# A change to a kernel

A Trainium2 kernel in raw Bass. Each change is traced through the code before it is run; then its result is given, and at the end why.

## The inputs

From the reference program:

~~~python
kernel_name = 'mk_prb_d1_jaxref_r8_d39e0a'
_drawn_inputs = setup_inputs
def setup_inputs(seed: int=0):
    np.random.seed(seed)
    _w = jnp.asarray
    def _L0_attn_setup():
        import jax, jax.numpy as jnp
        import numpy as np
        NUM_BUCKETS = 63
        def _rp_bucket(N):
            rel = jnp.arange(N)[None, :] - jnp.arange(N)[:, None]
            half = NUM_BUCKETS // 2
            return (jnp.clip(rel, -half, half) + half).astype(jnp.int32)
        key = jax.random.key(seed)
        ks = jax.random.split(key, 7)
        B, N, C, H = (4, 128, 128, 16)
        hd = C // H
        g = lambda k, shp, sc: jax.random.normal(k, shp, jnp.float32) * sc
        return {'x': g(ks[0], (B, N, C), 1.0), 'w_qkv': g(ks[1], (3 * C, C), C ** (-0.5)), 'w_proj': g(ks[2], (C, C), C ** (-0.5)), 'b_proj': jnp.zeros((C,), jnp.float32), 'rpe_q_table': g(ks[3], (H, hd, NUM_BUCKETS), 0.02), 'rpe_k_table': g(ks[4], (H, hd, NUM_BUCKETS), 0.02), 'rpe_v_table': g(ks[5], (H, NUM_BUCKETS, hd), 0.02)}
    _L0_attn_in = _L0_attn_setup()
    def _L0_ffn_setup():
        import jax, jax.numpy as jnp
        import numpy as np
        E = 64
        K = 6
        CAP = 64
        ROUTE_SCALE = 1.0
        key = jax.random.key(seed)
        ks = jax.random.split(key, 9)
        B, S, D, I = (2, 128, 128, 88)
        SI = 2 * I
        s = 0.02
        return {'x': jax.random.normal(ks[0], (B, S, D), jnp.float32), 'gate_w': jax.random.normal(ks[1], (E, D), jnp.float32) * s, 'gate_b': jnp.zeros((E,), jnp.float32), 'w1': jax.random.normal(ks[2], (E, I, D), jnp.float32) * s, 'w2': jax.random.normal(ks[3], (E, D, I), jnp.float32) * s, 'w3': jax.random.normal(ks[4], (E, I, D), jnp.float32) * s, 'ws1': jax.random.normal(ks[5], (SI, D), jnp.float32) * s, 'ws2': jax.random.normal(ks[6], (D, SI), jnp.float32) * s, 'ws3': jax.random.normal(ks[7], (SI, D), jnp.float32) * s}
    _L0_ffn_in = _L0_ffn_setup()
    _d = {'L0_attn_x': _L0_attn_in['x'], 'L0_attn_w_qkv': _L0_attn_in['w_qkv'], 'L0_attn_w_proj': _L0_attn_in['w_proj'], 'L0_attn_b_proj': _L0_attn_in['b_proj'], 'L0_attn_rpe_q_table': _L0_attn_in['rpe_q_table'], 'L0_attn_rpe_k_table': _L0_attn_in['rpe_k_table'], 'L0_attn_rpe_v_table': _L0_attn_in['rpe_v_table'], 'L0_ffn_gate_w': _L0_ffn_in['gate_w'], 'L0_ffn_gate_b': _L0_ffn_in['gate_b'], 'L0_ffn_w1': _L0_ffn_in['w1'], 'L0_ffn_w2': _L0_ffn_in['w2'], 'L0_ffn_w3': _L0_ffn_in['w3'], 'L0_ffn_ws1': _L0_ffn_in['ws1'], 'L0_ffn_ws2': _L0_ffn_in['ws2'], 'L0_ffn_ws3': _L0_ffn_in['ws3']}
    _x0 = _d['L0_attn_x']
    _d['L0_attn_x'] = jax.random.normal(jax.random.fold_in(jax.random.key(seed), 1), (4, 1024, 128), dtype=_x0.dtype)
    del _x0
    return _d
def setup_inputs(seed=0):
    import zlib
    import numpy as np
    out = dict(_drawn_inputs(seed))
    spreads = {'L0_attn_b_proj': (0.0, 0.367), 'L0_ffn_gate_b': (0.0, 0.8)}
    factors = {'L0_attn_rpe_q_table': 39.96,
     'L0_attn_rpe_k_table': 64.0,
     'L0_attn_rpe_v_table': 16.493,
     'L0_ffn_gate_w': 8.0,
     'L0_ffn_w1': 8.0,
     'L0_ffn_w2': 8.0,
     'L0_ffn_w3': 8.0,
     'L0_ffn_ws1': 8.0,
     'L0_ffn_ws2': 8.0,
     'L0_ffn_ws3': 8.0}
    for name, (base, spread) in spreads.items():
        noise = np.random.default_rng([zlib.crc32(name.encode()), seed]).standard_normal(out[name].shape)
        drawn = base * np.exp(spread * noise) if base else spread * noise
        out[name] = jnp.asarray(drawn.astype(out[name].dtype))
    for name, factor in factors.items():
        out[name] = (out[name] * factor).astype(out[name].dtype)
    return out
~~~

## The kernel

This version passes the check below. Parts that the changes do not touch are left out, as marked.

~~~python
from contextlib import ExitStack
import concourse.bass as bass
from concourse import mybir
F32 = mybir.dt.float32
BF16 = mybir.dt.bfloat16
I32 = mybir.dt.int32
ALU = mybir.AluOpType
ACT = mybir.ActivationFunctionType
AX = mybir.AxisListType
P = 128
COMBOS = 6
K_PART = [0, 0, 1, 1, 0, 2]
Q_PART = [0, 1, 0, 1, 2, 0]
TILE = 32
# ... lines 15 to 19 left out
ROW_M = 64
ROW_L = 73
ROW_K = 73
ROWS = 79
FAR = ROWS - ROW_M
# ... lines 25 to 28 left out
BIG = 1.0e30
def wait(eng, sem, value):
    if not isinstance(value, int) or value > 0:
        eng.wait_ge(sem, value)
# ... lines 33 to 44 left out
def program(nc, x, wqkvg, w_proj, b_proj, rk_far, rq_far, rk_dist, rq_dist, rv_rows, rv_far,
            gate_b, w13, w2, ws1, ws3, ws2, ident_c, tri_c, kconst_c, vmask_c, slot_c, out):
    B, N, C = x.shape
    T = B * N
    NB = T // P
    G = T // 512
    H = 16
    HD = C // H
    HEADS = B * H
    NJ = N // P
    E = gate_b.shape[1]
    I = w13.shape[3]
# ... lines 57 to 59 left out
    TOPK, CAP = 6, 64
    hm = 30
    ctx = ExitStack()
    with ctx:
        def sb(name, shape, dt=F32):
            return ctx.enter_context(nc.sbuf_tensor(name, shape, dt))
        def sem(name):
            return ctx.enter_context(nc.semaphore(name))
        def dram(name, shape, dt=F32):
# ... lines 69 to 76 stand in the diff
        aj_d = dram("aj_d", [N, P])
        xb_d = dram("xb_d", [E * CAP, C])
        yb_d = dram("yb_d", [E * CAP, C])
        X = sb("X", [P, NB, C])
        XNA = sb("XNA", [P, NB, C])
        VR = sb("VR", [P, B, H, NJ, HD])
        ON = sb("ON", [P, NB, C])
        TV = sb("TV", [P, H, VARS, HD])
        PT = sb("PT", [P, TILE + NJ * N + TILE])
        accm = sb("accm", [P, 2, N])
        Qs = sb("Qs", [ROWS, 4, N], BF16)
        Ks = sb("Ks", [ROWS, 4, N], BF16)
# ... lines 89 to 91 left out
        dq_e = sb("dq_e", [P, N])
        dq_s = sb("dq_s", [P, N])
        aj_e = sb("aj_e", [P, NJ, P])
# ... lines 95 to 103 left out
        ident = sb("ident", [P, P])
# ... lines 105 to 108 left out
        idx = sb("idx", [P, NB, 8], I32)
        wts = sb("wts", [P, TOPK, NB])
# ... lines 111 to 116 stand in the diff
                n *= s
            w = n if dt == F32 else n // 2
            a = t[:, at:at + w]
            if dt != F32:
                a = a.bitcast(dt)
            names = " ".join("abcd"[:len(shape) - 1])
# ... lines 123 to 161 stand in the diff
        wq_s, at = cut(WTf, at, [P, 3 * C + E])
        ws1_s, at = cut(WTf, at, [P, 2 * I])
        ws3_s, at = cut(WTf, at, [P, 2 * I])
        ws2_s, at = cut(WTf, at, [P, 2, C])
        bp_s, at = cut(WTf, at, [P, C])
        cqk, at = cut(WTf, at, [P, 2, 2 * H])
        st6, at = cut(WTf, at, [P, NB, 6])
        mean, at = cut(WTf, at, [P, NB])
        rstd, at = cut(WTf, at, [P, NB])
        tmpn, at = cut(WTf, at, [P, 2, NB])
        assert at <= 3072
        ygf = yg[:, :, :].rearrange("p a b -> p (a b)")
        at = 0
        gb_s, at = cut(ygf, at, [P, E])
        slot_s, at = cut(ygf, at, [P, E])
        trib, at = cut(ygf, at, [P, P], BF16)
        oneb, at = cut(ygf, at, [P, P], BF16)
# ... lines 179 to 188 stand in the diff
        tprt, _ = cut(ew2[:, :], 0, [P, 3, 2, P], BF16)
        W13 = [t[:, 0:8 * I].rearrange("p (m w i) -> p m w i", w=2, i=I) for t in (ew, ygf)]
# ... lines 191 to 194 left out
        EG = [dq_e[0:I, 256 * p:256 * p + 256] for p in range(2)]
        EY = [aj_e[0:CAP, 4 * p:4 * p + 4, :] for p in range(2)]
# ... lines 197 to 209 stand in the diff
        sh_psum, sh_silu, sh_ready, z_psum, z_added = (
            sem("sh_psum"), sem("sh_silu"), sem("sh_ready"), sem("z_psum"), sem("z_added"))
        c_psum, cf_ready, cqk_scaled = sem("c_psum"), sem("cf_ready"), sem("cqk_scaled")
# ... lines 213 to 221 stand in the diff
            sem("s1_ready"), sem("s1_read"), sem("s2_ready"), sem("s2_read"))
        accT_psum, mparts_ready, mrow_psum, mrow_ready = (
            sem("accT_psum"), sem("mparts_ready"), sem("mrow_psum"), sem("mrow_ready"))
        dq_psum, dq_copied, dq_out, dq_in = sem("dq_psum"), sem("dq_copied"), sem("dq_out"), sem("dq_in")
        aj_psum, aj_copied, aj_out = sem("aj_psum"), sem("aj_copied"), sem("aj_out")
        win_in, toe_in, toe_out = [sem("win_in0"), sem("win_in1")], sem("toe_in"), sem("toe_out")
        y_psum, ym_ready = sem("y_psum"), sem("ym_ready")
# ... lines 229 to 247 left out
        def turns(eng, count, body):
            for g in range(2):
                body(g, g % 2, 0)
            with eng.Fori(1, count // 2 - 1) as k:
                for p in range(2):
# ... lines 253 to 258 stand in the diff
            early = G * (HEADS - H) // HEADS
            return {(HEADS, 10): range(0, early // 2), (HEADS + 1, 0): range(early // 2, early),
                    (None, None): range(early, G)}.get((h, s), ())
        def load_rows(eng, e, p, done=None):
            eng.dma_start(XB[p], xb_d[bass.ds(e * 4 * CAP, 4 * CAP), :].rearrange("(a p) c -> p a c", p=P)).then_inc(done or xb_in[p], 16)
        def load_w13(eng, e, p, done=None):
            eng.dma_start(W13[p].rearrange("p m w i -> p (m w i)"),
                          w13[:, bass.ds(e * 4, 4), :, :].rearrange("p m w i -> p (m w i)")).then_inc(done or ew_in[p], 16)
        def load_w2(eng, e, p, done=None):
            eng.dma_start(W2[p][0:I, :, :], w2[:, bass.ds(e * 4, 4), :]).then_inc(done or w2_in[p], 16)
        def batch_of(h):
            b = h // H
            return b if isinstance(h, int) else nc.s_assert_within(
# ... lines 272 to 281 stand in the diff
            def parts_out(dst, src, part, sem_):
                for n in range(0, COMBOS, 2):
# ... lines 284 to 287 left out
                    sp.dma_start(dst[:, n:n + 2, :], view).then_inc(sem_, 16)
# ... lines 289 to 308 left out
            sp.wait_ge(zero_set, 1)
            sp.wait_ge(tv_ready, 1)
            edge = (REACH - DIST) // 2
            for lo, n, src in ((0, edge, Z[0:edge, 0:C]), (edge, DIST, Ym[0:DIST, 0:C]), (edge + DIST, edge, Ym[0:edge, C:2 * C])):
                sp.dma_start(toe_d[:, lo:lo + n, :].rearrange("h m d -> m h d"),
# ... lines 314 to 332 stand in the diff
                parts_out(q_stack[:, :, tok], QP[p], Q_PART, stacks_out[p])
                sp.wait_ge(k_cut, g + 1)
# ... lines 335 to 351 stand in the diff
                b, hh = batch_of(h), h % H
# ... lines 353 to 362 stand in the diff
            def shear(s, J0, J1, t):
                return rows(t, (P * J0 + TILE * s) * P + TILE - 1,
# ... lines 365 to 372 left out
            def iteration(i, c, peeled):
# ... lines 374 to 380 left out
                if on(2):
                    sp.wait_ge(dq_out, 16 * (h + 3))
                    wait(sp, aj_psum, 2 * h + 4)
                    sp.dma_start(dq_s[:, :], rows(dq_d, 1, [[DROW + 1, P], [1, N]])).then_inc(dq_in, 16)
                if on(-1):
                    window_in(h - 1, 1)
# ... lines 387 to 392 stand in the diff
                        sp.wait_ge(wt_in[(c + 1) % 4], 64 * (i + (c + 1) // 4 + 1))
                    sp.dma_start(aj_d.rearrange("(a p) n -> p a n", p=P), aj_e[:, :, :]).then_inc(aj_out, 16)
# ... lines 395 to 432 left out
            for g in range(G):
                sp.wait_ge(pj_add, g + 1)
                sp.dma_start(ov[:, g * 4:g * 4 + 4, :], X[:, g * 4:g * 4 + 4, :]).then_inc(stored, 16)
            sp.wait_ge(stored, 16 * G)
        @block.gpsimd
# ... lines 438 to 446 stand in the diff
                pool.memset(Vst[:, J, :, :, :], 1.0)
            pool.memset(zcol[:, :], 0.0).then_inc(zcol_set, 1)
            pool.sem_inc(pads_set, 1)
            pool.wait_ge(zcol_set, 1)
# ... lines 451 to 479 stand in the diff
            load_w2(pool, 0, 0, turn0_in)
# ... lines 481 to 501 left out
        def _(pe):
            def mm(o, l, r, start=True, stop=True):
                return pe.matmul(o, l, r, start=start, stop=stop, skip_group_check=True)
            pe.sem_inc(fin_psum, 1)
            pe.wait_ge(tabs_in, 48)
            def transposes(g):
# ... lines 508 to 514 stand in the diff
                for q in range(4):
# ... lines 516 to 519 left out
            def group(g, p, k2):
                XTp = XT[:, p, :]
                pe.wait_ge(xt_ready, g + 1)
                wait(pe, cf_ready, g)
                mm(PS[:, 1, :], wq_s[:, 0:C], XTp).then_inc(qk_psum, 1)
                wait(pe, vg_copied, g)
                for q in range(4):
                    ins = mm(PS[:, 3 + q // 2, (q % 2) * 192:(q % 2) * 192 + 192], XT[:, p, q * P:(q + 1) * P],
                             wq_s[:, 2 * C:3 * C + E], start=q % 2 == 0)
                ins.then_inc(vg_psum, 1)
                if not isinstance(g, int) or g > 0:
                    shared_out(g - 1)
                mm(PS[:, 2, :], wq_s[:, C:2 * C], XTp).then_inc(qk_psum, 1)
                mm(PS[0:I, 5, :], ws1_s[:, 0:I], XTp)
                mm(PS[0:I, 6, :], ws3_s[:, 0:I], XTp).then_inc(sh_psum, 1)
                mm(PS[0:I, 7, :], ws1_s[:, I:2 * I], XTp)
                pe.wait_ge(kf_ready, g + 1)
                mm(PS[0:I, 2, :], ws3_s[:, I:2 * I], XTp).then_inc(sh_psum, 1)
                if after(g, G):
                    transposes(g + 1)
                pe.wait_ge(qf_ready, g + 1)
                mm(PS[0:32, 1, :], cqk[:, 0, :], QF)
                mm(PS[32:64, 1, :], cqk[:, 1, :], KF).then_inc(c_psum, 1)
            transposes(0)
            pe.wait_ge(w_in, 16 * 14)
            for v in range(2):
                mm(PS[:, 6, v * P:(v + 1) * P], vm_s[:, v * P:(v + 1) * P], rvf_s, start=v == 0)
            ins = mm(PS[:, 7, 0:C], rev_s[0:DIST, :], rvr_s)
# ... lines 548 to 563 stand in the diff
                    t = 4 * J + s
                    w = span(TILE * (t - 1), TILE * (t + 2), half)
# ... lines 566 to 637 left out
            def misc_free(h, *which):
                for s, v, *per in which:
                    most = HEADS
                    wait(pe, s, (per[0] if per else 1) * (v if not isinstance(v, int) else min(v, most)))
            def project(groups, heads):
# ... lines 643 to 650 left out
                for g in groups:
# ... lines 652 to 655 left out
                    for q in range(4):
                        ins = mm(PS[:, 2 + g % 2, q * P:(q + 1) * P], accm[:, g % 2, q * P:(q + 1) * P], wp[:, :], start=q == 0)
                    ins.then_inc(pj_y, 1)
# ... lines 659 to 665 stand in the diff
                        unit(i, c + 1, s, 0)
# ... lines 667 to 694 left out
                    if s in (5, 7) and on(2):
# ... lines 696 to 701 left out
                        for a in range(4):
                            J = 4 * part + a
# ... lines 704 to 706 left out
                        for a in range(4):
                            J = 4 * part + a
# ... lines 709 to 711 left out
                    if s == 13 and on(-1):
                        misc_free(h, (mrow_ready, h + 1), (on_ready, h - 1), (aj_copied, h + 3, 2), (dq_copied, h + 4))
                        pe.wait_ge(toe_in, 16 * h)
# ... lines 715 to 720 stand in the diff
                            ins = mm(PS[TILE * q:TILE * q + HD, 4 + (c - 1) % 2, 0:256], ysel[:, q, :], Ym[:, :], start=False)
# ... lines 722 to 768 left out
        def _(act):
# ... lines 770 to 775 left out
            def group(g, p, k2):
                act.wait_ge(qk_psum, 2 * g + 1)
                wait(act, stacks_out[p], STORES * k2)
                wait(act, q_cut, g)
                wait(act, c_psum, g)
                act.activation(QF, PS[:, 1, :], ACT.Copy, scale=SC)
                act.activation(QP[p][:, 0, :], PS[:, 1, :], ACT.Copy, scale=SC).then_inc(qf_ready, 1)
                act.wait_ge(qk_psum, 2 * g + 2)
                wait(act, k_cut, g)
                act.activation(KF, PS[:, 2, :], ACT.Copy)
                act.activation(KP[p][:, 0, :], PS[:, 2, :], ACT.Copy).then_inc(kf_ready, 1)
                wait(act, sh_ready, 2 * g)
                for a in range(2):
                    act.wait_ge(sh_psum, 2 * g + a + 1)
                    act.activation(EX[0:I, a, :], PS[0:I, 5 + 2 * a, :], ACT.Silu).then_inc(sh_silu, 1)
                if after(g, G):
                    columns(g + 1, 1 - p)
                act.wait_ge(c_psum, g + 1)
                wait(act, c_cut, g)
# ... lines 795 to 810 stand in the diff
                act.activation(PT[:, TILE + N * J + 512 * half:TILE + N * J + 512 * half + 512],
                               PS[:, 2 + u % 2, :], ACT.Exp).then_inc(s2_read, 1)
# ... lines 813 to 818 left out
            def iteration(i, c, peeled):
                h = 4 * i + c
                on = lambda n: (not peeled) or 0 <= c + n < HEADS
                for s in range(SLOTS):
# ... lines 823 to 834 left out
                    if s == 11 and on(3):
                        act.wait_ge(dq_psum, h + 4)
                        wait(act, dq_out, 16 * (h + 3))
                        act.activation(dq_e[:, :], MISC, ACT.Copy).then_inc(dq_copied, 1)
                    if s in (5, 7) and on(2):
                        part = (s - 5) // 2
                        act.wait_ge(ajk_psum, 2 * h + 5 + part)
                        wait(act, aj_out, 16 * (h + 2))
# ... lines 843 to 848 stand in the diff
                        exps(i, c - 1, s + SLOTS - LAG)
# ... lines 850 to 884 left out
        def _(dve):
            n = [0]
            def step(ins):
# ... lines 888 to 893 stand in the diff
            ins.then_inc(bn_done, 1)
# ... lines 895 to 903 left out
            step(dve.tensor_scalar(rstd, rstd, 1e-5, None, ALU.add))
            dve.sem_inc(stats_ready, 1)
# ... lines 906 to 915 stand in the diff
            def shared_add(g):
# ... lines 917 to 923 stand in the diff
                    k[0] += 1
                    ins.then_inc(dve_step, 1)
                    dve.wait_ge(dve_step, g * PER + (base + k[0]))
                if after(g, G):
                    rows_of(g + 1)
                dve.wait_ge(xn_ready, g + 1)
# ... lines 930 to 945 left out
                ins.then_inc(vg_copied, 1)
                if not isinstance(g, int) or g > 0:
                    shared_add(g - 1)
# ... lines 949 to 954 stand in the diff
            step(dve.tensor_copy(mx[:, 0, 0:2], tres[:, :, LOW]))
            step(dve.tensor_tensor(tres[:, :, :], tres[:, :, :], mx[:, 0, 0:2].unsqueeze(2).broadcast_to([P, 2, P]), ALU.subtract))
# ... lines 957 to 972 left out
            hd = lambda a: a.rearrange("p (h d) -> p h d", h=H)
            dve.tensor_tensor(hd(Ym[:, C:2 * C]), TV[:, :, 1, :], TV[:, :, 0, :], ALU.subtract)
# ... lines 975 to 1038 stand in the diff
            def project(groups):
                dve.wait_ge(y_added, 5 * NB + 1)
                for g in groups:
# ... lines 1042 to 1057 stand in the diff
                    if on(1) and s >= 2:
                        dve.wait_ge(s1_ready, SLOTS * (h + 1) + s + 1)
                        dst = accm[:, (c + 1) % 2, 512 * (s % 2):512 * (s % 2) + 512]
                        dve.wait_ge(s1_read, SLOTS * (h + 1) + max(2, s - 1))
                        dve.tensor_tensor(dst, PS[:, s % 2, :], dst, ALU.max).then_inc(s1_read, 1)
# ... lines 1063 to 1081 left out
                    if s == 9 and on(-2):
                        hh = h - 2
# ... lines 1084 to 1087 left out
                        dst = ON[:, :, :].rearrange("p (b j) (h d) -> p b h j d", b=B, h=H)[
# ... lines 1089 to 1091 left out
                    if s in (5, 7) and on(2):
# ... lines 1093 to 1097 left out
                        dve.tensor_tensor(w, q6, w, ALU.add).then_inc(aj_copied, 1)
                    if s == 13 and on(-1):
                        dve.wait_ge(y_psum, h)
                        wait(dve, rel_done, h - 1)
                        dve.tensor_tensor(Ym[:, :].rearrange("p (t a x) -> p a t x", t=NJ, x=4),
# ... lines 1103 to 1114 stand in the diff
            def silu(e, p, k):
                dve.wait_ge(ex_silu, e + 1)
                wait(dve, ex_y, e - 1)
                dve.tensor_tensor(EG[p], PS[0:I, 2 + p, 256:512], EH[p], ALU.mult).then_inc(ex_g, 1)
# ... lines 1119 to 1122 left out
def kernel(**inputs):
# ... lines 1124 to 1127 left out
    H, HD, NBK = a["attn_rpe_q_table"].shape
    C = H * HD
    E, D = a["ffn_gate_w"].shape
    I = a["ffn_w1"].shape[1]
# ... lines 1132 to 1187 left out
~~~

## The check

Each version is built for the chip and then run in the instruction-level simulator with its race detector on. The run must end, and the outputs must be finite and agree with the reference within bounds. A version can fail by a data race, a semaphore race, a deadlock, NaN or inf, wrong values, a read of memory that it has not written, or a refusal by the build. The simulator fills memory that was never written with NaN and refuses most reads of bytes that still belong to an earlier tile. The race detector takes semaphore waits and drains, with what follows from them, as order. Queue order serves between TensorE's matmuls and transposes, except in the row-tile case below; on another engine it does not order a compute instruction's write after an earlier compute instruction's read, whatever the distance. It also counts as data races, when nothing orders them, two engines on one PSUM bank and 32-partition quadrant, reads included; two matmuls from different row tiles of one tiling mode into one bank and quadrant; and two Pool instructions in which different Q7 cores both read or both write the same 16 partitions, the cores being counted from each operand's start partition. A wait on an engine's compute instruction covers its earlier compute instructions. Most reads of SBUF or PSUM bytes last written under another tensor's name are refused, padding included.

## Change 1, to the kernel above

~~~diff
--- before.py
+++ after.py
@@ -69,8 +69,9 @@
             return nc.dram_tensor(name, shape, dt, kind="Internal").ap()
         q_stack = dram("q_stack", [H * HD, COMBOS, T], BF16)
         k_stack = dram("k_stack", [H * HD, COMBOS, T], BF16)
-        q_far = dram("q_far", [H, FAR, T], BF16)
-        k_far = dram("k_far", [H, FAR, T], BF16)
+        q_far = dram("q_far", [H, 6, T], BF16)
+        k_far = dram("k_far", [H, 6, T], BF16)
+        zero_d = dram("zero_d", [3, N], BF16)
         tab_stack = dram("tab_stack", [H * HD, COMBOS, 2, P], BF16)
         dq_d = dram("dq_d", [P, DROW])
         toe_d = dram("toe_d", [H, REACH, HD])
@@ -111,6 +112,7 @@
         ew = sb("ew", [P, 4 * 2 * I])
         ew2 = sb("ew2", [P, 4 * C])
         exb = sb("exb", [P, 2, C])
+        LG = sb("LG", [P, NB, E])
         def cut(t, at, shape, dt=F32):
             n = 1
             for s in shape[1:]:
@@ -123,39 +125,38 @@
             kw = {"abcd"[k]: shape[k + 1] for k in range(len(shape) - 1)}
             return (a.rearrange(f"p ({names}) -> p {names}", **kw) if len(shape) > 2 else a), at + w
         at = 0
-        LG, at = cut(PT, at, [P, NB, E])
-        RB, at = cut(PT, at, [P, NB, E])
-        RC, at = cut(PT, at, [P, NB, E])
-        RD, at = cut(PT, at, [P, NB, E])
         ONf = ON[:, :, :].rearrange("p a b -> p (a b)")
-        at = 0
-        RV66, at = cut(ONf, at, [P, NB, E + 2])
-        maskb, at = cut(ONf, at, [P, NB, E], BF16)
-        half_total, at = cut(ONf, at, [P, E], BF16)
+        QB = NB // 4
+        at = NB * C // 2
+        RB, at = cut(ONf, at, [P, QB, E])
+        RC, at = cut(ONf, at, [P, QB, E])
+        RD, at = cut(ONf, at, [P, QB, E])
+        maskb, at = cut(ONf, at, [P, QB, E], BF16)
+        prevb, at = cut(ONf, at, [P, QB, E], BF16)
         assert at <= NB * C
+        RV66, at = cut(ew, 0, [P, QB, E + 2])
         accf = accm[:, :, :].rearrange("p a b -> p (a b)")
-        prevb, at = cut(accf, 0, [P, NB, E], BF16)
         WPf = WP[:, :, :].rearrange("p a b -> p (a b)")
         TOEf = TOE[:, :, :].rearrange("p a b -> p (a b)")
-        XN, at = cut(accf, 0, [P, 4, C])
-        XT, at = cut(accf, at, [P, 2, 512])
+        XT, at = cut(accf, 0, [P, 2, 512])
         QF, at = cut(accf, at, [P, 512])
-        CF, QR = dq_e[:, 0:512], dq_e[:, 512:N]
+        CF, fz = cut(PT, 0, [P, 512])
+        QR, fz = cut(PT, fz, [P, 512])
         KR, CR = WPf[:, 0:512], WPf[:, 512:N]
-        QP = [cut(dq_s, 0, [P, 3, 512], BF16)[0]]
+        QP0, fz = cut(PT, fz, [P, 3, 512], BF16)
+        QP = [QP0]
         KP = [cut(TOEf, 0, [P, 3, 512], BF16)[0]]
         CP = [cut(TOEf, 768, [P, 3, 512], BF16)[0]]
-        fz = 0
-        QP1, fz = cut(ONf, fz, [P, 3, 512], BF16)
-        KP1, fz = cut(ONf, fz, [P, 3, 512], BF16)
-        CP1, fz = cut(ONf, fz, [P, 3, 512], BF16)
+        QP1, fz = cut(PT, fz, [P, 3, 512], BF16)
+        KP1, fz = cut(PT, fz, [P, 3, 512], BF16)
+        CP1, fz = cut(PT, fz, [P, 3, 512], BF16)
         QP.append(QP1)
         KP.append(KP1)
         CP.append(CP1)
-        KF, fz = cut(ONf, fz, [P, 512])
-        Z, fz = cut(ONf, fz, [P, 1024])
-        aje = aj_e[:, :, :].rearrange("p a b -> p (a b)")
-        EX, at = cut(aje, 0, [P, 2, 512])
+        KF, fz = cut(PT, fz, [P, 512])
+        EX, fz = cut(PT, fz, [P, 2, 512])
+        Z, fz = cut(PT, fz, [P, 1024])
+        assert fz <= TILE + NJ * N
         WTf = WT[:, :, :, :].rearrange("p a b c -> p (a b c)")
         at = 0
         HG, at = cut(WTf, at, [P, 2, 512])
@@ -179,10 +180,10 @@
         rmax, at = cut(ygf, at, [P, NB])
         rsum, at = cut(ygf, at, [P, NB])
         top8, at = cut(ygf, at, [P, NB, 8])
+        carry, at = cut(ygf, at, [P, E], BF16)
         assert at <= TOPK * C
         rvr_s = WPf[0:DIST, N:N + C]
         rev_s = WPf[:, N + C:N + 2 * C]
-        ones = ew[0:H, C:C + 512].bitcast(BF16)
         vm_s = WPf[0:2, N + 2 * C:N + 2 * C + 2 * P]
         rvf_s = ew[0:2, 0:C]
         tres = exb
@@ -197,13 +198,13 @@
         PS = ctx.enter_context(nc.psum_tensor("PS", [P, 8, 512], F32))
         MISC = PS[:, 6:8, :].rearrange("p a b -> p (a b)")
         w_in, x_in, c_in, tabs_in = sem("w_in"), sem("x_in"), sem("c_in"), sem("tabs_in")
-        zero_set, one_set, zeros_out, ones_out, zcol_set = (
-            sem("zero_set"), sem("one_set"), sem("zeros_out"), sem("ones_out"), sem("zcol_set"))
+        zero_set, one_set, zeros_out, xb_zeroed, zcol_set = (
+            sem("zero_set"), sem("one_set"), sem("zeros_out"), sem("xb_zeroed"), sem("zcol_set"))
         psum_zeroed, pads_set = sem("psum_zeroed"), sem("pads_set")
         dve_step, cut_step = sem("dve_step"), sem("cut_step")
         bn_done, max_step, rden_ready = sem("bn_done"), sem("max_step"), sem("rden_ready")
         stats_ready, rstd_ready = sem("stats_ready"), sem("rstd_ready")
-        xn_ready, xna_copied = sem("xn_ready"), sem("xna_copied")
+        xn_ready, c_half = sem("xn_ready"), sem("c_half")
         xt_psum, xt_ready, qk_psum, qf_ready, kf_ready = (
             sem("xt_psum"), sem("xt_ready"), sem("qk_psum"), sem("qf_ready"), sem("kf_ready"))
         vg_psum, vg_copied = sem("vg_psum"), sem("vg_copied")
@@ -213,9 +214,9 @@
         q_cut, k_cut, c_cut, stacks_out = sem("q_cut"), sem("k_cut"), sem("c_cut"), [sem("stacks_out0"), sem("stacks_out1")]
         tv_psum, tv_ready, tabs_cut, tabs_out = (
             sem("tv_psum"), sem("tv_ready"), sem("tabs_cut"), sem("tabs_out"))
-        route_max, route_exp, mask_ready, pos_psum, pos_read, idx_ready, wts_ready = (
+        route_max, route_exp, mask_ready, pos_psum, pos_read, idx_ready, pt_free = (
             sem("route_max"), sem("route_exp"), sem("mask_ready"), sem("pos_psum"), sem("pos_read"),
-            sem("idx_ready"), sem("wts_ready"))
+            sem("idx_ready"), sem("pt_free"))
         stack_in = [sem(f"stack_in{r}") for r in range(4)]
         wt_in = [sem(f"wt_in{r}") for r in range(4)]
         s1_ready, s1_read, s2_ready, s2_read = (
@@ -253,6 +254,9 @@
                     body(2 * k + p, p, k)
             for g in range(count - 2, count):
                 body(g, g % 2, g // 2)
+        def routing(h):
+            q, j = divmod(h + 3, 6)
+            return (q, j) if 0 <= q < 4 else (None, None)
         def after(g, count, n=1):
             return not isinstance(g, int) or g + n < count
         def projected(h, s):
@@ -272,10 +276,10 @@
                 b, 0, B - 1, skip_runtime_bounds_check_because="the loops' heads are below HEADS")
         def rows(t, offset, pattern):
             return bass.AP(t.tensor, offset, pattern)
-        STACKS = 16 * 5
+        STACKS = 16 * 7
         STORES = 16 * (3 + 3 + 4)
-        ONES = 16 * 5 * (T // 1024)
-        ZEROS = 16 * (2 + E * CAP // 1024 + 3 * (T // 1024))
+        ZEROS = 16 * 3
+        XB_ZEROS = 16 * (E * CAP // 1024)
         block = ctx.enter_context(nc.Block())
         @block.sync
         def _(sp):
@@ -314,19 +318,7 @@
                              src.rearrange("p (h d) -> p h d", h=H)).then_inc(toe_out, 16)
             sp.dma_start(dq_d[:, 0:N], Z[:, :]).then_inc(zeros_out, 16)
             sp.dma_start(dq_d[:, N:DROW], Z[:, 0:P]).then_inc(zeros_out, 16)
-            for n in range(E * CAP // 1024):
-                sp.dma_start(xb_d[n * 1024:(n + 1) * 1024, :].rearrange("(p a) n -> p (a n)", p=P),
-                             Z[:, :]).then_inc(zeros_out, 16)
-            Zb = Z[0:H, :].bitcast(BF16)
-            for n in range(3):
-                for m in range(T // 1024):
-                    sp.dma_start(q_far[:, n, m * 1024:(m + 1) * 1024], Zb[:, 0:1024]).then_inc(zeros_out, 16)
-            sp.wait_ge(one_set, 1)
-            one3 = ones.unsqueeze(1).broadcast_to([H, 3, 1024])
-            for m in range(T // 1024):
-                cols = slice(m * 1024, (m + 1) * 1024)
-                for dst, n in ((q_far, 6), (q_far, 12), (k_far, 0), (k_far, 3), (k_far, 9)):
-                    sp.dma_start(dst[:, n:n + 3, cols], one3).then_inc(ones_out, 16)
+            sp.dma_start(zero_d, Z[0:3, 0:N // 2].bitcast(BF16)).then_inc(zeros_out, 16)
             def stores(g, p, k2):
                 tok = bass.ds(g * 512, 512)
                 sp.wait_ge(q_cut, g + 1)
@@ -335,17 +327,16 @@
                 parts_out(k_stack[:, :, tok], KP[p], K_PART, stacks_out[p])
                 sp.wait_ge(c_cut, g + 1)
                 for m in range(2):
-                    sp.dma_start(q_far[:, 3 + 6 * m:6 + 6 * m, tok], CP[p][16 * m:16 * m + 16, :, :]).then_inc(stacks_out[p], 16)
-                    sp.dma_start(k_far[:, 6 + 6 * m:9 + 6 * m, tok], CP[p][32 + 16 * m:48 + 16 * m, :, :]).then_inc(stacks_out[p], 16)
-            turns(sp, G, stores)
+                    sp.dma_start(q_far[:, 3 * m:3 * m + 3, tok], CP[p][16 * m:16 * m + 16, :, :]).then_inc(stacks_out[p], 16)
+                    sp.dma_start(k_far[:, 3 * m:3 * m + 3, tok], CP[p][32 + 16 * m:48 + 16 * m, :, :]).then_inc(stacks_out[p], 16)
+            for g in range(G):
+                stores(g, g % 2, g // 2)
             sp.wait_ge(zeros_out, ZEROS)
             for p in range(2):
                 sp.wait_ge(stacks_out[p], STORES * (G // 2))
             sp.wait_ge(tabs_out, 96)
             sp.wait_ge(toe_out, 48)
-            sp.wait_ge(pads_set, 1)
-            sp.wait_ge(ones_out, ONES)
-            sp.wait_ge(idx_ready, 1)
+            sp.wait_ge(pads_set, 2)
             sp.wait_ge(psum_zeroed, 1)
             def load_stacks(i, c):
                 h, r = (4 * i + c) % HEADS, c % 4
@@ -353,10 +344,13 @@
                 tok = bass.ds(b * N, N)
                 qs = q_stack.rearrange("(h d) n t -> h (d n) t", h=H)[bass.ds(hh, 1), :, tok].rearrange("a n t -> (a n) t")
                 sp.dma_start(Qs[0:48, r, :], qs).then_inc(stack_in[r], 16)
-                sp.dma_start(Qs[ROW_M:ROWS, r, :], q_far[bass.ds(hh, 1), :, tok].rearrange("a n t -> (a n) t")).then_inc(stack_in[r], 16)
+                sp.dma_start(Qs[ROW_M:ROW_M + 3, r, :], zero_d).then_inc(stack_in[r], 16)
+                sp.dma_start(Qs[ROW_M + 6:ROW_M + 12, r, :], q_far[bass.ds(hh, 1), :, tok].rearrange("a n t -> (a n) t")).then_inc(stack_in[r], 16)
                 ks = k_stack.rearrange("(h d) n t -> h (d n) t", h=H)[bass.ds(hh, 1), :, tok].rearrange("a n t -> (a n) t")
                 sp.dma_start(Ks[0:48, r, :], ks).then_inc(stack_in[r], 16)
-                sp.dma_start(Ks[ROW_M:ROWS, r, :], k_far[bass.ds(hh, 1), :, tok].rearrange("a n t -> (a n) t")).then_inc(stack_in[r], 16)
+                for m, row in ((0, ROW_M + 3), (1, ROW_M + 12)):
+                    sp.dma_start(Ks[row:row + 3, r, :],
+                                 k_far[bass.ds(hh, 1), 3 * m:3 * m + 3, tok].rearrange("a n t -> (a n) t")).then_inc(stack_in[r], 16)
                 sp.dma_start(tab[0:48, r, :, :],
                              tab_stack.rearrange("(h d) n v p -> h (d n) v p", h=H)[bass.ds(hh, 1), :, :, :].rearrange(
                                  "a n v p -> (a n) v p")).then_inc(stack_in[r], 16)
@@ -387,6 +381,10 @@
                 if on(3):
                     wait(sp, s2_ready, SLOTS * h)
                     load_stacks(i, c + 3)
+                if c == -3:
+                    for n in range(E * CAP // 1024):
+                        sp.dma_start(xb_d[n * 1024:(n + 1) * 1024, :].rearrange("(p a) n -> p (a n)", p=P),
+                                     Z[:, :]).then_inc(xb_zeroed, 16)
                 if on(2):
                     sp.wait_ge(aj_copied, 2 * h + 6)
                     if not peeled or c + 1 >= 0:
@@ -438,9 +436,8 @@
         def _(pool):
             pool.memset(Z, 0.0).then_inc(zero_set, 1)
             pool.dma_start(trib, tri_c).then_inc(c_in, 16)
-            pool.memset(ones, 1.0)
             pool.memset(oneb, 1.0).then_inc(one_set, 1)
-            pool.memset(Ks[:, :, :], 0.0)
+            pool.memset(Ks[0:ROW_M, :, :], 0.0)
             pool.memset(Qs[:, :, :], 1.0)
             pool.memset(tab[:, :, :, :], 0.0)
             for J in range(2):
@@ -451,29 +448,29 @@
             zero_row = zcol[:, :].broadcast_to([P, 512])
             pool.wait_ge(c_in, 16)
             def group(g, p, k2):
-                pool.wait_ge(xn_ready, g + 1)
-                pool.tensor_copy(XNA[:, bass.ds(g * 4, 4), :], XN).then_inc(xna_copied, 1)
-                for m, (F, R, Pt, rdy, done, np_) in enumerate(
-                        ((KF, KR, KP[p], kf_ready, k_cut, P), (CF, CR, CP[p], cf_ready, c_cut, 64))):
-                    def gstep(ins, k):
-                        ins.then_inc(cut_step, 1)
-                        pool.wait_ge(cut_step, g * 6 + (3 * m + k))
-                    pool.wait_ge(rdy, g + 1)
-                    gstep(pool.tensor_tensor(R[0:np_, :], F[0:np_, :], Pt[0:np_, 0, :], ALU.subtract), 1)
-                    gstep(pool.tensor_tensor(Pt[0:np_, 1, :], R[0:np_, :], zero_row[0:np_, :], ALU.add), 2)
-                    gstep(pool.tensor_tensor(R[0:np_, :], R[0:np_, :], Pt[0:np_, 1, :], ALU.subtract), 3)
-                    pool.tensor_tensor(Pt[0:np_, 2, :], R[0:np_, :], zero_row[0:np_, :], ALU.add).then_inc(done, 1)
-            turns(pool, G, group)
-            pool.wait_ge(idx_ready, 1)
-            pool.wait_ge(xna_copied, G)
+                def gstep(ins, k):
+                    ins.then_inc(cut_step, 1)
+                    pool.wait_ge(cut_step, g * 4 + k)
+                pool.wait_ge(kf_ready, g + 1)
+                gstep(pool.tensor_tensor(KR, KF, KP[p][:, 0, :], ALU.subtract), 1)
+                gstep(pool.tensor_tensor(KP[p][:, 1, :], KR, zero_row, ALU.add), 2)
+                gstep(pool.tensor_tensor(KR, KR, KP[p][:, 1, :], ALU.subtract), 3)
+                pool.tensor_tensor(KP[p][:, 2, :], KR, zero_row, ALU.add).then_inc(k_cut, 1)
+                pool.wait_ge(c_half, g + 1)
+                gstep(pool.tensor_tensor(CR[0:64, :], CR[0:64, :], CP[p][0:64, 1, :], ALU.subtract), 4)
+                pool.tensor_tensor(CP[p][0:64, 2, :], CR[0:64, :], zero_row[0:64, :], ALU.add).then_inc(c_cut, 1)
+            for g in range(G):
+                group(g, g % 2, g // 2)
+            pool.wait_ge(xn_ready, G)
+            pool.wait_ge(xb_zeroed, XB_ZEROS)
             for blk in range(NB):
+                pool.wait_ge(idx_ready, blk // QB + 1)
                 for k in range(TOPK):
                     pool.indirect_dma_start(
                         out=xb_d, out_offset=bass.IndirectOffsetOnAxis(ap=idx[:, blk, k:k + 1], axis=0),
                         in_=XNA[:, blk, :], in_offset=None, bounds_check=E * CAP - 1, oob_is_err=False,
                     ).then_inc(scattered, 16)
             pool.wait_ge(tabs_out, 96)
-            pool.wait_ge(ones_out, ONES)
             pool.wait_ge(scattered, 16 * NB * TOPK)
             load_rows(pool, 0, 0, turn0_in)
             load_w13(pool, 0, 0, turn0_in)
@@ -508,7 +505,7 @@
                 pe.wait_ge(xn_ready, g + 1)
                 wait(pe, z_added, g - 1)
                 for q in range(4):
-                    ins = pe.transpose(PS[:, 0, q * P:(q + 1) * P], XN[:, q, :], ident[:, :])
+                    ins = pe.transpose(PS[:, 0, q * P:(q + 1) * P], XNA[:, 4 * g + q, :], ident[:, :])
                 ins.then_inc(xt_psum, 1)
             def shared_out(g):
                 pe.wait_ge(sh_ready, 2 * g + 2)
@@ -548,16 +545,14 @@
             ins.then_inc(tv_psum, 1)
             pe.wait_ge(tv_ready, 1)
             pe.wait_ge(cqk_scaled, 1)
-            turns(pe, G, group)
+            for g in range(G):
+                group(g, g % 2, g // 2)
             shared_out(G - 1)
-            pe.wait_ge(mask_ready, 1)
-            pe.wait_ge(z_added, G)
-            for m in range(NB // 8):
-                mm(PS[:, m, :], trib, maskb[:, 8 * m:8 * m + 8, :].rearrange("p a e -> p (a e)"), stop=False)
-                mm(PS[:, m, :], oneb, prevb[:, 8 * m:8 * m + 8, :].rearrange("p a e -> p (a e)"),
-                   start=False).then_inc(pos_psum, 1)
-            pe.wait_ge(pos_read, 1)
             pe.wait_ge(psum_zeroed, 1)
+            def positions(q):
+                pe.wait_ge(mask_ready, q + 1)
+                mm(PS[:, 7, :], trib, maskb[:, :, :].rearrange("p a e -> p (a e)"), stop=False)
+                mm(PS[:, 7, :], oneb, prevb[:, :, :].rearrange("p a e -> p (a e)"), start=False).then_inc(pos_psum, 1)
             def bias(bank, half, J, r):
                 ins = None
                 for s in range(4):
@@ -659,7 +654,10 @@
             def iteration(i, c, peeled):
                 h = 4 * i + c
                 on = lambda n: (not peeled) or 0 <= c + n < HEADS
+                q_r, j_r = routing(h)
                 for s in range(SLOTS):
+                    if s == 0 and j_r == 2:
+                        pe.wait_ge(pos_read, q_r + 1)
                     if projected(h if peeled else -1, s):
                         project(projected(h, s), HEADS - H)
                     if on(1):
@@ -715,6 +713,9 @@
                         for part in range(2):
                             pe.wait_ge(win_in[part], 16 * h)
                         near(h - 1)
+                    if s == 13 and j_r == 1:
+                        misc_free(h, (dq_copied, h + 4))
+                        positions(q_r)
                     if s == 15 and on(-1):
                         pe.wait_ge(ym_ready, h)
                         for q in range(4):
@@ -795,16 +796,18 @@
                 act.activation(CF[0:64, :], PS[0:64, 1, :], ACT.Copy)
                 act.activation(CP[p][0:64, 0, :], PS[0:64, 1, :], ACT.Copy).then_inc(cf_ready, 1)
             columns(0, 0)
-            turns(act, G, group)
-            act.wait_ge(route_max, 1)
-            act.activation(RB[:, :, :].rearrange("p a e -> p (a e)"), RB[:, :, :].rearrange("p a e -> p (a e)"),
-                           ACT.Exp).then_inc(route_exp, 1)
+            for g in range(G):
+                group(g, g % 2, g // 2)
+            def route_exps(q):
+                act.wait_ge(route_max, q + 1)
+                act.activation(RB[:, :, :].rearrange("p a e -> p (a e)"), RB[:, :, :].rearrange("p a e -> p (a e)"),
+                               ACT.Exp).then_inc(route_exp, 1)
             def exps(i, c, u):
                 h = 4 * i + c
                 act.wait_ge(s2_ready, SLOTS * h + u + 1)
                 J, half = u // 2, u % 2
                 if isinstance(h, int) and h == 0 and u == 0:
-                    act.wait_ge(wts_ready, 1)
+                    act.wait_ge(pt_free, 1)
                 if half == 0:
                     wait(act, pv_done, NJ * (h - 1) + J + 1)
                     wait(act, win_in[J // 4], 16 * h)
@@ -843,6 +846,8 @@
                         act.activation(aj_e[:, 4 * part:4 * part + 4, 0:DIST],
                                        PS[:, 7, :].rearrange("p (a n) -> p a n", n=P)[:, :, 0:DIST],
                                        ACT.Copy).then_inc(ajk_copied, 1)
+                    if s == 7 and routing(h)[1] == 0:
+                        route_exps(routing(h)[0])
                     if s >= LAG and on(0):
                         exps(i, c, s - LAG)
                     if s < LAG and on(-1):
@@ -888,6 +893,7 @@
                 n[0] += 1
                 ins.then_inc(dve_step, 1)
                 dve.wait_ge(dve_step, n[0])
+            dve.memset(Ks[ROW_M:ROWS, :, :], 1.0).then_inc(pads_set, 1)
             dve.wait_ge(x_in, 64)
             for k in range(NB):
                 ins = dve.bn_stats(st6[:, k, :], X[:, k, :])
@@ -906,10 +912,8 @@
             dve.wait_ge(rstd_ready, 1)
             step(dve.reciprocal(rstd, rstd))
             def rows_of(g):
-                wait(dve, xt_psum, g)
-                wait(dve, xna_copied, g)
                 for q in range(4):
-                    ins = dve.tensor_scalar(XN[:, q, :], X[:, bass.ds(g * 4 + q, 1), :].rearrange("p a c -> p (a c)"),
+                    ins = dve.tensor_scalar(XNA[:, 4 * g + q, :], X[:, bass.ds(g * 4 + q, 1), :].rearrange("p a c -> p (a c)"),
                                             mean[:, bass.ds(g * 4 + q, 1)], rstd[:, bass.ds(g * 4 + q, 1)],
                                             ALU.subtract, ALU.mult)
                 ins.then_inc(xn_ready, 1)
@@ -917,7 +921,11 @@
                 dve.wait_ge(z_psum, g + 1)
                 dve.tensor_tensor(X[:, bass.ds(g * 4, 4), :], X[:, bass.ds(g * 4, 4), :],
                                   PS[:, 0, :].rearrange("p (q c) -> p q c", q=4), ALU.add).then_inc(z_added, 1)
-            PER = 3
+            PER = 4
+            def far_half(g, p, gstep):
+                dve.wait_ge(cf_ready, g + 1)
+                gstep(dve.tensor_tensor(CR[0:64, :], CF[0:64, :], CP[p][0:64, 0, :], ALU.subtract))
+                dve.tensor_copy(CP[p][0:64, 1, :], CR[0:64, :]).then_inc(c_half, 1)
             def group(g, p, k2):
                 k = [0]
                 def gstep(ins):
@@ -949,6 +957,7 @@
                 for a in range(2):
                     dve.wait_ge(sh_silu, 2 * g + a + 1)
                     dve.tensor_tensor(HG[0:I, a, :], PS[0:I, 6 if a == 0 else 2, :], EX[0:I, a, :], ALU.mult).then_inc(sh_ready, 1)
+                far_half(g, p, gstep)
                 assert k[0] == PER
             rows_of(0)
             dve.wait_ge(tabs_in, 48)
@@ -975,64 +984,76 @@
             ins = dve.tensor_tensor(hd(Ym[:, 0:C]), hd(PS[:, 7, 0:C]), TV[:, :, 0, :], ALU.subtract)
             ins.then_inc(tv_ready, 1)
             base = n[0]
-            turns(dve, G, group)
+            for g in range(G):
+                group(g, g % 2, g // 2)
             shared_add(G - 1)
             n[0] = base + PER * G
-            dve.wait_ge(zeros_out, ZEROS)
-            for p in range(2):
-                dve.wait_ge(stacks_out[p], STORES * (G // 2))
             def over_e(a):
-                return a.unsqueeze(2).broadcast_to([P, NB, E])
-            dve.wait_ge(z_added, G)
-            dve.wait_ge(vg_copied, G)
-            step(dve.tensor_reduce(rmax, LG, AX.X, ALU.max))
-            step(dve.tensor_tensor(RB, LG, over_e(rmax), ALU.subtract))
-            dve.sem_inc(route_max, 1)
-            dve.wait_ge(route_exp, 1)
-            step(dve.tensor_reduce(rsum, RB, AX.X, ALU.add))
-            step(dve.reciprocal(rsum, rsum))
-            step(dve.tensor_tensor(LG, RB, over_e(rsum), ALU.mult))
-            dve.memset(RV66[:, :, E:E + 2], BIG)
-            step(dve.tensor_tensor(RV66[:, :, 0:E], LG, gb_s[:, :].unsqueeze(1).broadcast_to([P, NB, E]), ALU.add))
-            for blk in range(NB):
-                ins = dve.max(top8[:, blk, :], RV66[:, blk, :])
-            step(ins)
-            for blk in range(NB):
-                ins = dve.match_replace(RV66[:, blk, :], top8[:, blk, :], RV66[:, blk, :], -BIG)
-            step(ins)
-            step(dve.tensor_scalar(maskb, RV66[:, :, 0:E], -BIG, None, ALU.is_equal))
-            dve.wait_ge(xna_copied, G)
-            half = NB // 2
-            dve.memset(prevb[:, 0, :], 0.0)
-            step(dve.tensor_copy(prevb[:, half + 1, :], maskb[:, half, :]))
-            for blk in range(1, half):
-                dve.tensor_tensor(prevb[:, blk, :], prevb[:, blk - 1, :], maskb[:, blk - 1, :], ALU.add)
-                if blk < half - 1:
-                    ins = dve.tensor_tensor(prevb[:, half + blk + 1, :], prevb[:, half + blk, :], maskb[:, half + blk, :], ALU.add)
+                return a.unsqueeze(2).broadcast_to([P, QB, E])
+            def weights(q, k):
+                b8 = slice(QB * q, QB * q + QB)
+                step(dve.tensor_tensor(RB, RC, top8[:, b8, k:k + 1].broadcast_to([P, QB, E]), ALU.is_equal))
+                step(dve.tensor_tensor(RB, RB, RD, ALU.mult))
+                step(dve.tensor_reduce(wts[:, k, b8], RB, AX.X, ALU.add))
+            def previous(b):
+                step(dve.tensor_tensor(prevb[:, b, :], prevb[:, b - 1, :], maskb[:, b - 1, :], ALU.add))
+            def route(q, j, s):
+                b8 = slice(QB * q, QB * q + QB)
+                blocks = range(QB * q, QB * q + QB)
+                if (j, s) == (0, 6):
+                    step(dve.tensor_reduce(rmax[:, b8], LG[:, b8, :], AX.X, ALU.max))
+                    dve.tensor_tensor(RB, LG[:, b8, :], over_e(rmax[:, b8]), ALU.subtract).then_inc(route_max, 1)
+                if (j, s) == (0, 11):
+                    dve.wait_ge(route_exp, q + 1)
+                    step(dve.tensor_reduce(rsum[:, b8], RB, AX.X, ALU.add))
+                    step(dve.reciprocal(rsum[:, b8], rsum[:, b8]))
+                    step(dve.tensor_tensor(LG[:, b8, :], RB, over_e(rsum[:, b8]), ALU.mult))
+                if (j, s) == (0, 14):
+                    dve.memset(RV66[:, :, E:E + 2], BIG)
+                    step(dve.tensor_tensor(RV66[:, :, 0:E], LG[:, b8, :], gb_s[:, :].unsqueeze(1).broadcast_to([P, QB, E]), ALU.add))
+                    for blk in blocks:
+                        ins = dve.max(top8[:, blk, :], RV66[:, blk - QB * q, :])
                     step(ins)
-                else:
-                    step(dve.memset(prevb[:, half, :], 0.0))
-            step(dve.tensor_tensor(half_total, prevb[:, half - 1, :], maskb[:, half - 1, :], ALU.add))
-            step(dve.tensor_tensor(prevb[:, half:, :], prevb[:, half:, :],
-                                   half_total.unsqueeze(1).broadcast_to([P, half, E]), ALU.add))
-            dve.sem_inc(mask_ready, 1)
-            dve.wait_ge(one_set, 1)
-            for m in range(NB // 8):
-                dve.wait_ge(pos_psum, m + 1)
-                pos = PS[:, m, :].rearrange("p (a e) -> p a e", e=E)
-                b8 = slice(8 * m, 8 * m + 8)
-                step(dve.scalar_tensor_tensor(out=RD[:, b8, :], in0=pos, scalar=float(CAP), in1=maskb[:, b8, :],
-                                              op0=ALU.is_lt, op1=ALU.mult))
-                step(dve.tensor_tensor(RC[:, b8, :], pos, slot_s[:, :].unsqueeze(1).broadcast_to([P, 8, E]), ALU.add))
-                step(dve.tensor_tensor(RC[:, b8, :], RC[:, b8, :], RD[:, b8, :], ALU.mult))
-            dve.sem_inc(pos_read, 1)
-            for blk in range(NB):
-                ins = dve.max(top8[:, blk, :], RC[:, blk, :])
-            step(ins)
-            step(dve.tensor_scalar(RV66[:, :, 0:8], top8, 0.5, 2.0 * E * CAP, ALU.is_lt, ALU.mult))
-            step(dve.tensor_tensor(RV66[:, :, 0:8], RV66[:, :, 0:8], top8, ALU.add))
-            step(dve.tensor_scalar(RV66[:, :, 0:8], RV66[:, :, 0:8], -1.0, None, ALU.add))
-            dve.tensor_copy(idx[:, :, :], RV66[:, :, 0:8]).then_inc(idx_ready, 1)
+                if (j, s) == (1, 6):
+                    for blk in blocks:
+                        ins = dve.match_replace(RV66[:, blk - QB * q, :], top8[:, blk, :], RV66[:, blk - QB * q, :], -BIG)
+                    step(ins)
+                    if q == 0:
+                        step(dve.memset(carry, 0.0))
+                if (j, s) == (1, 8):
+                    step(dve.tensor_copy(prevb[:, 0, :], carry))
+                    step(dve.tensor_scalar(maskb, RV66[:, :, 0:E], -BIG, None, ALU.is_equal))
+                    for b in range(1, 4):
+                        previous(b)
+                if (j, s) == (1, 11):
+                    for b in range(4, QB):
+                        previous(b)
+                    dve.tensor_tensor(carry, prevb[:, QB - 1, :], maskb[:, QB - 1, :], ALU.add).then_inc(mask_ready, 1)
+                if (j, s) == (1, 14):
+                    dve.wait_ge(pos_psum, q + 1)
+                    pos = PS[:, 7, :].rearrange("p (a e) -> p a e", e=E)
+                    step(dve.tensor_tensor(RC, pos, slot_s[:, :].unsqueeze(1).broadcast_to([P, QB, E]), ALU.add))
+                    dve.scalar_tensor_tensor(out=RD, in0=pos, scalar=float(CAP), in1=maskb,
+                                             op0=ALU.is_lt, op1=ALU.mult).then_inc(pos_read, 1)
+                if (j, s) == (2, 6):
+                    dve.wait_ge(pos_read, q + 1)
+                    step(dve.tensor_tensor(RC, RC, RD, ALU.mult))
+                    for blk in blocks:
+                        ins = dve.max(top8[:, blk, :], RC[:, blk - QB * q, :])
+                    step(ins)
+                if (j, s) == (2, 8):
+                    at = RV66[:, :, 0:8]
+                    step(dve.tensor_scalar(at, top8[:, b8, :], 0.5, 2.0 * E * CAP, ALU.is_lt, ALU.mult))
+                    step(dve.tensor_tensor(at, at, top8[:, b8, :], ALU.add))
+                    step(dve.tensor_scalar(at, at, -1.0, None, ALU.add))
+                    dve.tensor_copy(idx[:, b8, :], at).then_inc(idx_ready, 1)
+                if (j, s) == (2, 11):
+                    step(dve.tensor_tensor(RD, RD, LG[:, b8, :], ALU.mult))
+                    weights(q, 0)
+                if s in (6, 11) and 3 <= j:
+                    k = 2 * j - 5 + (s == 11)
+                    if k < TOPK:
+                        weights(q, k)
             dve.memset(PS[:, 4, 0:256], 0.0)
             step(dve.memset(PS[:, 5, 0:256], 0.0))
             dve.memset(aj_e[:, :, DIST:P], 0.0)
@@ -1042,16 +1063,10 @@
                     dve.wait_ge(pj_y, g + 1)
                     dve.tensor_tensor(X[:, g * 4:g * 4 + 4, :], X[:, g * 4:g * 4 + 4, :],
                                       PS[:, 2 + g % 2, :].rearrange("p (a c) -> p a c", a=4), ALU.add).then_inc(pj_add, 1)
-            def weights(k):
-                step(dve.tensor_tensor(RB, RC, top8[:, :, k:k + 1].broadcast_to([P, NB, E]), ALU.is_equal))
-                step(dve.tensor_tensor(RB, RB, RD, ALU.mult))
-                step(dve.tensor_reduce(wts[:, k, :], RB, AX.X, ALU.add))
             dve.sem_inc(psum_zeroed, 1)
             def iteration(i, c, peeled):
                 h = 4 * i + c
                 on = lambda m: (not peeled) or 0 <= c + m < HEADS
-                if peeled and c == -3:
-                    step(dve.tensor_tensor(RD, RD, LG, ALU.mult))
                 for s in range(SLOTS):
                     if projected(h if peeled else -1, s):
                         project(projected(h, s))
@@ -1103,12 +1118,17 @@
                                           PS[:, 6, 0:256].rearrange("p (a t x) -> p a t x", t=NJ, x=4),
                                           ymask[:, :].unsqueeze(1).unsqueeze(1).broadcast_to([P, 8, NJ, 4]),
                                           ALU.mult).then_inc(ym_ready, 1)
-                if peeled and c < 0:
-                    for k in range(2 * c + 6, 2 * c + 8):
-                        weights(k)
-                if peeled and c == -1:
+                    q_r, j_r = routing(h)
+                    if q_r is not None:
+                        route(q_r, j_r, s)
+                if c == -1:
+                    dve.wait_ge(zeros_out, ZEROS)
+                    dve.wait_ge(xb_zeroed, XB_ZEROS)
+                    dve.wait_ge(toe_out, 48)
+                    for p in range(2):
+                        dve.wait_ge(stacks_out[p], STORES * (G // 2))
                     dve.memset(PT[:, 0:TILE], 0.0)
-                    dve.memset(PT[:, TILE + NJ * N:], 0.0).then_inc(wts_ready, 1)
+                    dve.memset(PT[:, TILE + NJ * N:], 0.0).then_inc(pt_free, 1)
             steps = iterations(dve, iteration)
             next(steps)
             dve.wait_ge(dq_out, 16 * (hm + 3))
~~~

### Trace

1. Hunks in order.
- DRAM: `q_far`, `k_far` shrink to [H,6,T]; `zero_d` [3,N] is new.
- SBUF: new `LG` [P,32,64], 8 KiB a partition.
- Cuts: `RB`, `RC`, `RD`, `maskb`, `prevb` move into `ON` from word 2048; `RV66` into `ew`; `XN` goes; `CF`, `QR`, `QP0`, `QP1`, `KP1`, `CP1`, `KF`, `EX`, `Z` move into `PT`.
- `carry` cut from `ygf`; `ones` removed.
- Semaphores: `xb_zeroed`, `c_half`, `pt_free` replace `ones_out`, `xna_copied`, `wts_ready`.
- `routing(h)`; STACKS 112, ZEROS 48, XB_ZEROS 64.
- SP: `zero_d` store, new far rows, unrolled stores, `pads_set` 2, seven loads, `xb_d` zeroing at c == -3.
- Pool: `Ks[0:ROW_M]` memset, new cut chain, scatter per quarter.
- PE: transposes read `XNA`; `positions(q)` in bank 7.
- ACT: `route_exps`, `pt_free`.
- DVE: `Ks` pad memset, `far_half`, PER 4, `route`, `PT` edge memsets.

2. Sizes. T=4096, NB=32, G=8, HEADS=64, NJ=8, QB=8, I=88.
- `ON` cut: 2048+3·512+2·256 = 4096 ≤ 4096.
- `PT` cut: 512+512+4·768+512+1024+1024 = 6656 ≤ 8224.
- `ew` holds 704 words, `RV66` needs 8·66 = 528.
- `ygf` gains 32 words: 64+64+64+64+32+32+256+32 = 608 ≤ 768.
- The SBUF total cannot be formed, since several tensors are left out.

3. Is `routing(h)` given an int? `divmod(h + 3, 6)` followed by `0 <= q < 4` needs a Python number. `batch_of` and `peeled` show that `h` may be symbolic. `iterations` is left out. The printed `hm = 30` and `next(steps)` suggest a split at head 30, beyond the last routed head (q=3, j=5: h=20), but the lines that decide it are not printed, so this stays an open risk without a finding.

4. DMA counts. `zeros_out`: two `dq_d` stores plus `zero_d` give 48. `load_stacks`: Qs three, Ks 1+2, tab one: 7·16 = 112. `xb_zeroed`: 4096/1024 = 4 DMAs, 64. `pads_set`: Pool 1 plus DVE 1 equals 2. `STORES` 3+3+4 is unchanged. Every count meets its constant.

5. Far rows, offsets from ROW_M. Old Q: 0-2 zero, 3-5 cq0, 6-8 one, 9-11 cq1, 12-14 one; old K: 0-5 one, 6-8 ck0, 9-11 one, 12-14 ck1. New Q: 0-2 zero, 3-5 one (memset), 6-8 cq0, 9-11 cq1, 12-14 one; new K: 0-2 one, 3-5 ck0, 6-11 one, 12-14 ck1. Over rows 0-8 both give cq0+ck0; rows 9-14 are unchanged. ROW_L = 73 is offset 9, so that split survives. Values agree.

6. Pad memsets against the loads. DVE's `Ks[ROW_M:ROWS]` starts at partition 64 and carries `pads_set`. Pool's `Qs` memset precedes `zcol` and Pool waits `zcol_set`; SP waits `k_cut` increments that follow, which cover it. Pool and DVE touch disjoint `Ks` partitions. Ordered.

7. `cut_step`: four steps a group; g=0 waits 1..4, g=7 waits 29..32. DVE `PER`: old 3 plus one `gstep` in `far_half` is 4, as `assert k[0] == PER` wants.

8. Does `far_half` overwrite `CR` while Pool reads it? Pool's last read in group g carries `c_cut`; ACT waits `wait(act, c_cut, g)` before `cf_ready` g+1 of group g; DVE waits `cf_ready`. So group g's write follows group g-1's reads. ACT's rewrite of `CF`: `c_cut` follows `c_half`, which follows DVE's read. `CP[p][:,1]` against the store of group g-2: ACT waits `stacks_out[p]`. `KR` between groups: ACT waits `k_cut` g before `kf_ready` g+1. No cycle: `cf_ready` needs `c_psum`, which needs only `qf_ready` and earlier PE work.

9. Removed waits in `rows_of`. `XNA[:, 4g+q]` is distinct per group, so no reuse remains; PE waits `xn_ready`, Pool waits `xn_ready` G. Closed by disjoint slices.

10. `route`, DVE neighbours, q=0 (h=-3..2).
- (0,6): `RB` write carries `route_max`; ACT's in-place Exp carries `route_exp`; (0,11) waits it. For q=1 the `RB` write follows stepped `weights`. `LG` reads follow the steps on DVE after `vg_copied` instructions only if a later self-wait covers them: group 7's `far_half` gstep does.
- (0,14): the unstepped memset is covered by the next `step` before `max`. For q=1, `RV66` was last read by the `idx` copy, and (2,11) steps followed.
- (1,8): `carry` is memset for q=0; for q≥1 its write is covered by the (1,14) step. `maskb` and `prevb` were read by PE for q-1, and `pos_psum` was waited.
- (1,14): `RC` stepped, `RD` carries `pos_read`; (2,6) waits it.
- Weights: (2,11) k=0; j=3: k=1,2; j=4: k=3,4; j=5: k=5, and 6 is skipped. All six are written.
- `top8[b8]` rewrite at (2,6) follows the stepped `match_replace`.

11. Aliases. `ON` words 2048 onward are blocks 16-31, batches 2 and 3, written from head 32; routing ends at h=20 and DVE's steps cover its reads. The old prologue users of `ON` moved to `PT`. `RV66` overlaps `rvf_s = ew[0:2, 0:C]`, read by PE before `tv_psum`, which DVE consumed for `tv_ready`. `load_w13` into `ew` and `ygf` follows `scattered`, hence `idx_ready` 4, the last `RV66` read; `weights` reads neither region's cut except `top8` in `ygf`, and the p=1 load lines are left out.

12. Bank 7, `positions`. It runs at s=13 for h = -2, 4, 10, 16.
- h=-2: ACT copies MISC (banks 6-7) at s=11 giving `dq_copied` h+4 = 2; `misc_free(h, (dq_copied, h + 4))` waits that. Earlier aj readers of banks 6 and 7 at s=5,7: ACT's come before s=11 in its queue; DVE's `aj_copied` instruction at s=7 precedes the `mask_ready` instruction at s=11.
- h=4: the s=13 block runs `near(3)`; the printed DVE reader uses `PS[:, 6, 0:256]`; `near` is left out.
- Next PE use: it follows `pe.wait_ge(pos_read, q_r + 1)` at s=0 of j=2.
- Between s=13 and s=15 ACT's printed reads are banks 2-3.
- `trib` and `oneb`: the old `one_set` wait went. PE is ordered through `c_psum`... not from Pool; correcting: `k_cut` → ACT → `kf_ready` 2 → PE, and `k_cut` follows Pool's `c_in` wait and the `oneb` memset.
- Cycle check: `pos_read` at DVE s=14 needs only `pos_psum` from PE s=13, which needs `mask_ready` from DVE s=11. Slots ascend.

13. `PT` handover. `Z` sits at words 5632-6655. The first Exp waits `pt_free`, issued after `zeros_out`, `xb_zeroed`, `toe_out` 48 and both `stacks_out`. `stacks_out` implies `q_cut`, `k_cut`, `c_cut`. PE's read of `KF` is covered through `c_psum` → `cf_ready`; `EX` reads by DVE through its own steps. `dve.wait_ge(toe_out, 48)` at c=-1: could later increments blur it? SP already waits 48, and 48 is a whole-batch value. It remains a mild semaphore risk.

14. Scatter. Zeroing DMAs precede it through `xb_zeroed` 64; block 0 waits `idx_ready` 1, block 31 waits 4. `c == -3` occurs only in the first peeled trip.

15. Weighing. No fault follows from the printed lines. Open risks rest on unprinted code: a symbolic `h` in `routing`, the SBUF total, `near`'s bank. The riskiest new access is `positions` writing bank 7, closed by `misc_free(h, (dq_copied, h + 4))`, `mask_ready` and `pe.wait_ge(pos_read, q_r + 1)`. The forecast is a pass, with moderate confidence.

Verdict before the run: it passes the check (chance of passing: 57 in 100).

### Result

The version passed the check. It also gave the right result on a Trainium2 chip.

## Why change 1 passed

A near version failed with a data race:

~~~text
RaceCondition: Serialization hazard (Pool instruction with Q7 core 4 writing SBUF partitions 64-79 then Pool instruction with Q7 core 0 writing SBUF partitions 64-79): the earlier instruction is Pool instruction #7 and engine Pool is only synchronized with Pool instructions through #4 when the current instruction issues; two Q7 cores both reading, or both writing, the same 16 SBUF partitions at the same time can corrupt data and hang the Pool engine (seen on trn2 hardware). Make the Pool engine wait for the earlier instruction's completion before it issues the current one.
Earlier instruction:
[cut]
~~~

From that version to this one:

~~~diff
--- before.py
+++ after.py
@@ -337,5 +337,5 @@
             sp.wait_ge(tabs_out, 96)
             sp.wait_ge(toe_out, 48)
-            sp.wait_ge(pads_set, 1)
+            sp.wait_ge(pads_set, 2)
             sp.wait_ge(psum_zeroed, 1)
             def load_stacks(i, c):
@@ -439,5 +439,4 @@
             pool.memset(oneb, 1.0).then_inc(one_set, 1)
             pool.memset(Ks[0:ROW_M, :, :], 0.0)
-            pool.memset(Ks[ROW_M:ROWS, :, :], 1.0)
             pool.memset(Qs[:, :, :], 1.0)
             pool.memset(tab[:, :, :, :], 0.0)
@@ -895,4 +894,5 @@
                 ins.then_inc(dve_step, 1)
                 dve.wait_ge(dve_step, n[0])
+            dve.memset(Ks[ROW_M:ROWS, :, :], 1.0).then_inc(pads_set, 1)
             dve.wait_ge(x_in, 64)
             for k in range(NB):
~~~

The place most open to failure is the new fill of ones in `Ks[ROW_M:ROWS]`, partitions 64-78. The check counts Q7 cores from each operand's start partition and calls it a race when different cores write the same 16 partitions in two unordered Pool instructions.

In the near version `pool.memset(Ks[ROW_M:ROWS, :, :], 1.0)` starts at partition 64, so core 0 writes 64-79. A Pool write that starts at partition 0 reaches 64-79 through core 4. The message names this pair: core 4 first (#7), then core 0, with Pool synchronized only through #4. The core 4 instruction is likely a memset from partition 0; its identity is cut. On trn2 this has been seen to corrupt data and hang the engine, as the message says; the near version of this kernel was not run on a chip.

This version moves the fill to `dve.memset(Ks[ROW_M:ROWS, :, :], 1.0).then_inc(pads_set, 1)`. Every printed Pool operand then starts at partition 0, as in the original, whose `pool.memset(Ks[:, :, :], 0.0)` covered all rows. `sp.wait_ge(pads_set, 2)` takes both increments, so the `k_far` loads into those rows follow the DVE fill.

The rule comes from the check and the message. The Trainium skill, "GPSIMD Engine Reference", says consecutive Pool instructions are no barrier between cores.

The trace in hindsight. Steps 4 and 6 touched the deciding lines (`pads_set` 2, DVE's memset at partition 64) but never named the Q7 core rule that makes the engine choice matter.

Step 11 left one point open. Its "`weights` reads neither region's cut except `top8` in `ygf`" and "routing ends at h=20" are right, but `idx_ready` 4 comes at h=17, before the last `weights` reads, so `scattered` does not cover them; the cover lies in left-out lines.

Steps 2, 3, 11 and 12 rested on left-out lines. The pass settles them: SBUF fits, `routing(h)` builds, `near` does not collide with `positions`, and the `toe_out` wait of step 13 raised no semaphore race.

To carry over. When a change splits a Pool memset so that one piece starts above partition 0, count Q7 cores from each operand's start partition and check that no unsynchronized Pool neighbour writes the same 16 partitions from another core. If the piece moves to another engine, check that the consumer's wait count includes its increment.
